# A change to a kernel

A Trainium2 kernel in raw Bass. Each change is traced through the code before it is run; then its result is given, and at the end why.

## The kernel

This version passes the check below. Parts that the changes do not touch are left out, as marked.

~~~python
import numpy as np
import concourse.bass as bass
from concourse import mybir
from contextlib import ExitStack
F32, BF16, I32 = mybir.dt.float32, mybir.dt.bfloat16, mybir.dt.int32
ALU, ACT, AX = mybir.AluOpType, mybir.ActivationFunctionType, mybir.AxisListType
P = 128
def build_program(nc, x, src, dst, edge_weight, Ws, bs, aw, ab, Wq, Wk, Wv, Wo, bo, ln1_g, ln1_b, W1, b1, W2, b2,
                  ln2_g, ln2_b, W_fx, b_fx, W_x, b_x, W_slice, b_slice, W_q, W_k, W_v, W_out, b_out,
                  temperature, out):
    N, D = x.shape
    NE = src.shape[0]
    HG, _, DG = Ws.shape
    DEPTH, FF = b1.shape
    HM = 8
    DH = D // HM
    HF = temperature.shape[1]
    DF = W_slice.shape[0]
    G = W_slice.shape[1]
    SL = HF * G
    PAIRS = HF // 2
    R = 125
    NT = N // R
    assert NT * R == N and DF == 64 and G == 64 and DH == 32 and D == 256 and FF == 1024
    GT = 4
    groups = [(t, min(GT, NT - t)) for t in range(0, NT, GT)]
    NGR = len(groups)
    KC = D // P
    FB = FF // P
    QKV = 3 * D
    SCALE_MIX = float(DH) ** -0.25
    SCALE_FFN = float(DF) ** -0.5
    LAST = DEPTH - 1
    tiles = lambda s: groups[s][1]
    cols_of = lambda s: groups[s][1] * R
    pairs = lambda s: groups[s][1] // 2
    ER = 125
    EC = NE // ER
    assert ER * EC == NE
    HALF = -(-EC // 2)
    TE = 4
    TH = TE // 2
    BLK, HB = TE * P, TH * P
    NB = -(-((NE + NT * (HB - 1)) // HB) // 2)
    NH = 2 * NB
    SLOTS = NB * TE
    ROW = HG * DG + HG
    WF = ROW + HG
    TJ = next(j for j in range(1, NH + 1) if NH % j == 0 and NH // j <= P)
    TP = NH // TJ
    RC = -(-SLOTS // P)
    COUNT_STEP = 4 + NT // 2 + 3
    HALF_STEPS = NT // 4 + 1
    SORT_STEPS = COUNT_STEP + 1 + 2 * HALF_STEPS
    stages = []
    def put(us, stage, *at):
        stages.append(((stage, *at), us))
    def feed_forward_up(l, s):
        put(1.05 * tiles(s) / GT, "h2_t", l, s)
        for f in range(FB):
            put(1.7 * tiles(s) / GT, "up", l, s, f)
    def feed_forward_down(l, s, i):
        for h in range(2):
            put(1.75, "down", l, s, i, h)
    def attend(l, s, i):
        put(1.8, "attend", l, s, i)
    def keys(l, s):
        put(1.05 * tiles(s) / GT, "h1_t", l, s)
        put(3.5 * tiles(s) / GT, "keys", l, s)
    def queries(l, s):
        for i in range(pairs(s)):
            put(1.8, "queries", l, s, i)
    def turn(stage, l, s):
        put(1.05 * tiles(s) / GT, stage, l, s)
    def context(l, s):
        put(3.7 * tiles(s) / GT, "context", l, s)
    now = lambda: sum(us for _, us in stages)
    END, PRE = NGR - 1, NGR - 2
    def last_groups(l):
        queries(l, PRE)
        context(l, PRE)
        keys(l, END)
        put(0.0, "q_norm", l, PRE)
        queries(l, END)
        turn("q_t", l, PRE)
        turn("ek_t", l, END)
        context(l, END)
        put(12.0, "finish", l)
        put(0.0, "q_norm", l, END)
        turn("q_t", l, END)
    for s in range(NGR):
        put(1.05, "x_t", s)
        if s >= 2:
            turn("ek_t", 0, s - 2)
        if s >= 1:
            put(1.05, "h1_t", 0, s - 1)
        if s >= 2:
            context(0, s - 2)
        if s >= 1:
            put(3.5, "keys", 0, s - 1)
        if s >= 2:
            turn("q_t", 0, s - 2)
        if 1 <= s <= PRE:
            queries(0, s - 1)
        put(1.15 * tiles(s), "feats", s)
        if 1 <= s <= PRE:
            put(0.0, "q_norm", 0, s - 1)
    mixed = now()
    turn("ek_t", 0, PRE)
    last_groups(0)
    for l in range(DEPTH):
        for s in range(2):
            for i in range(pairs(s)):
                attend(l, s, i)
            put(0.0, "ln2", l, s) if s == 0 else None
        feed_forward_up(l, 0)
        put(0.0, "ln2", l, 1)
        for s in range(1, NGR + 1):
            if 2 <= s < NGR:
                attend(l, s, 0)
                if l < LAST:
                    put(0.0, "q_norm", l + 1, s - 2)
                    turn("ek_t", l + 1, s - 2)
                for i in range(1, pairs(s)):
                    attend(l, s, i)
                put(0.0, "ln2", l, s)
                if l < LAST:
                    context(l + 1, s - 2)
            for i in range(tiles(s - 1)):
                feed_forward_down(l, s - 1, i)
                if i == 0 and 2 <= s < NGR and l < LAST:
                    turn("q_t", l + 1, s - 2)
                if i == 0 and s == NGR and l < LAST:
                    turn("ek_t", l + 1, PRE)
            put(0.0, "h1" if l < LAST else "total", *((l, s - 1) if l < LAST else (s - 1,)))
            if s < NGR:
                feed_forward_up(l, s)
                if l < LAST:
                    keys(l + 1, s - 1)
                    if s < END:
                        queries(l + 1, s - 1)
        if l < LAST:
            last_groups(l + 1)
    added = now()
    beside = []
    at = 20.0
    for k in range(SORT_STEPS):
        beside.append((at, ("sort", k)))
        at += 16.0 if at < mixed else 7.5
        if k == COUNT_STEP + HALF_STEPS:
            sorted_half = at
    edges_at = sorted_half + 1.45 * EC + 10.0
    beside.append((edges_at, ("edges",)))
    beside.append((edges_at + 25.0, ("rows",)))
    OTHERS_US = {"context": lambda l, s: 0.9, "keys": lambda l, s: 2.2 * tiles(s) / GT, "queries": lambda *a: 1.4,
                 "q_norm": lambda l, s: 3.0 * tiles(s) / GT, "attend": lambda *a: 0.7, "up": lambda *a: 0.5,
                 "ln2": lambda l, s: 4.5 * tiles(s) / GT, "down": lambda *a: 0.2, "finish": lambda l: 12.0,
                 "h1": lambda l, s: 4.5 * tiles(s) / GT, "total": lambda s: 1.2 * tiles(s) / GT}
    spare, most, at, room = [], 0.0, 0.0, 0.0
    for item, us in stages:
        inside = edges_at + 45.0 <= at <= added - 20.0
        spare.append(most if inside else None)
        at += us
        if inside:
            room += us - (OTHERS_US[item[0]](*item[1:]) if item[0] in OTHERS_US else 0.0)
            most = max(most, room)
    apart = most / (NB + 4)
    blocks = []
    for k in range(NB + 4):
        blocks.append((k * apart, ("edge", k)))
        if 2 <= k <= NB + 1:
            blocks.append(((k + 0.5) * apart, ("edge_exp", k)))
    beside.append((added - 6.0, ("join", 0)))
    order, at = [], 0.0
    for (item, us), free in zip(stages, spare):
        while blocks and free is not None and blocks[0][0] <= free:
            order.append(blocks.pop(0)[1])
        whole = item[0] != "down" or item[3:] == (0, 0) or item[3] % 2 == 0 and item[4] == 0
        while beside and beside[0][0] <= at and (whole or beside[0][1] != ("sort", COUNT_STEP)):
            if beside[0][1] == ("join", 0):
                order += [block for _, block in blocks]
                blocks = []
            order.append(beside.pop(0)[1])
        order.append(item)
        at += us
    order += [item for _, item in beside]
    for s in range(NGR + 1):
        if s < NGR:
            order.append(("slice_logits", s))
        if s + 1 < NGR:
            order.append(("join", s + 1))
        if s >= 1:
            order.append(("slice_sums", s - 1))
        if s < NGR:
            order.append(("slice_norm", s))
    order.append(("tokens",))
    for s in range(NGR):
        order.append(("output", s))
    A_FILLS = {"setup": lambda *a: 1 + PAIRS, "x_t": lambda *a: KC, "ek_t": lambda l, s: pairs(s), "q_t": lambda *a: KC,
               "h1_t": lambda *a: KC, "keys": lambda *a: KC, "feats": lambda s: tiles(s), "finish": lambda *a: KC + 1,
               "h2_t": lambda *a: KC, "up": lambda *a: 1, "rows": lambda: 2 * -(-RC // 4), "slice_logits": lambda *a: KC,
               "slice_sums": lambda *a: PAIRS, "tokens": lambda: PAIRS + 6 + PAIRS // 2}
    V_FILLS = {"setup": lambda *a: PAIRS, "context": lambda *a: 1, "queries": lambda *a: 1, "attend": lambda *a: 1,
               "down": lambda l, s, i, h: i % 2 * h, "finish": lambda *a: 1,
               "slice_logits": lambda s: tiles(s), "slice_sums": lambda *a: PAIRS // 2,
               "tokens": lambda: PAIRS + 1, "output": lambda s: pairs(s)}
    a_at, v_at, na, nv = {}, {}, 0, 0
    for item in [("setup",), *order]:
        a_at[item], v_at[item] = na, nv
        na += A_FILLS[item[0]](*item[1:]) if item[0] in A_FILLS else 0
        nv += V_FILLS[item[0]](*item[1:]) if item[0] in V_FILLS else 0
        nv += item == ("sort", COUNT_STEP)
    dram = lambda name, shape, dt=F32: nc.dram_tensor(name, shape, dt, kind="Internal").ap()
    table_d = dram("gather_table", (N, ROW))
# ... lines 215 to 218 left out
    x_d = [dram(f"residual{i}", (N, D)) for i in range(2)]
    q_d = dram("queries", (NGR, P, KC * GT * R))
    sw_d = dram("slice_weights", (NGR, P, PAIRS * GT * R))
    bias_d = dram("bias_parts", (3, 2 * DEPTH * D + D), BF16)
    wls_d = dram("slice_logit_weights", (P, KC * SL))
    ctx = ExitStack()
    with ctx:
        sb = lambda name, shape, dt=F32: ctx.enter_context(nc.sbuf_tensor(name, shape, dt))
        sem = lambda name: ctx.enter_context(nc.semaphore(name))
# ... lines 228 to 234 left out
        BFEAT, BSL, BO = 0, WF, WF + SL
        B2 = BO + DEPTH * D
        BOUT = B2 + DEPTH * D
        NBIAS = BOUT + D
        bias3 = sb("bias3", [3, NBIAS], BF16)
        cols = sb("cols", [P, P])
        NLN = DEPTH * KC
        NCOL = 4 * NLN + DEPTH * FB + PAIRS
# ... lines 243 to 245 left out
        W1_sb = sb("W1_sb", [P, KC * FF])
        W2_sb = sb("W2_sb", [P, FB * D])
        xs = [sb(f"xs{i}", [R, GT * D]) for i in range(3)]
        h1b = [sb(f"h1_{i}", [R, GT * D]) for i in range(2)]
# ... lines 250 to 256 left out
        qT_in = sb("qT_in", [P, KC * GT * R])
        gT = sb("gT", [P, FB * GT * R])
        ACC = max(NT * ROW, 13000)
        acc = sb("acc", [P, ACC])
        arena = sb("arena", [P, max(3 * SLOTS + 4 * TE * ROW + 4 * TE * R + 4 * BLK // 2, 8448 + PAIRS * GT * R)])
        as3 = sb("as3", [P, NT * 3 * HG], BF16)
        awe = sb("awe", [P, HG])
# ... lines 264 to 273 left out
        bank_a = [ctx.enter_context(nc.psum_tensor(f"bank_a{i}", [P, 512], F32)) for i in range(3)]
        bank_v = [ctx.enter_context(nc.psum_tensor(f"bank_v{i}", [P, 512], F32)) for i in range(3)]
        bank_e = [ctx.enter_context(nc.psum_tensor(f"bank_e{i}", [P, 512], F32)) for i in range(2)]
        ps_sum = [b[0:R, 0:ROW] for b in bank_e]
        ps_as = bank_e[0][:, 272:272 + TE * 3 * HG]
        NA, NV = len(bank_a), len(bank_v)
        col_ln = lambda kind, l, c: cols[:, kind * NLN + l * KC + c:kind * NLN + l * KC + c + 1]
        col_b1 = lambda l, f: cols[:, 4 * NLN + l * FB + f:4 * NLN + l * FB + f + 1]
        bias_rows = lambda at, n: bias3[:, at:at + n]
        bc = lambda ap, shape: ap.to_broadcast(shape)
# ... lines 284 to 296 left out
        KB = DEPTH * D // P
        NFLAT = 2 * KB + KC
# ... lines 299 to 316 left out
        SA = 0
        def carve(n, rows=ER):
            nonlocal SA
            SA += n
            return acc[0:rows, SA - n:SA]
# ... lines 322 to 370 left out
        NSW = len(sw_in)
# ... lines 372 to 374 left out
        UT = gT[:, 0:KC * SL].rearrange("p (c g) -> p c g", c=KC)
# ... lines 376 to 401 left out
        a_full, a_done, v_full, v_done = sem("a_full"), sem("a_done"), sem("v_full"), sem("v_done")
# ... lines 403 to 408 left out
        q_set, k_diff, k_bias, kh_set = sem("q_set"), sem("k_diff"), sem("k_bias"), sem("kh_set")
# ... lines 410 to 413 left out
        q_exp, k_alpha, w_relu, w_exp, sw_exp, lg_exp = (sem("q_exp"), sem("k_alpha"), sem("w_relu"), sem("w_exp"),
                                                         sem("sw_exp"), sem("lg_exp"))
        nth = lambda p, s: NGR * p + s + 1
# ... lines 417 to 424 left out
        queries_end = lambda l, s: v_end("queries", l, s, pairs(s) - 1)
        down_end = lambda l, s: v_end("down", l, s, tiles(s) - 1, 1)
# ... lines 427 to 441 left out
        def _(e):
            def load_x(p, s, source):
                slot, _ = x_loaded(p, s)
                if use(p, s) >= 3:
                    before = divmod(use(p, s) - 3, NGR)
                    if before[0] <= DEPTH:
                        e.wait_ge(*x_stored(*before))
                    else:
                        e.wait_ge(join_set, before[1] + 1)
                    if before[0] < DEPTH:
                        e.wait_ge(h1_set, nth(*before))
                e.dma_start(tiles_of(x_of(p, s), s), node_rows(source, s)).then_inc(slot, 16)
            def store_x(p, s, d):
                slot, _ = x_stored(p, s)
                e.dma_start(node_rows(d, s), tiles_of(x_of(p, s), s)).then_inc(slot, 16)
            def load_rows(d_sem, to, of, c):
                e.dma_start(to.rearrange("p (c n) -> p c n", c=c), of.rearrange("(c p) n -> p c n", p=P))\
                    .then_inc(d_sem, 16)
            def load_qkv(l):
                for j, a in enumerate((Wq, Wk, Wv)):
                    e.dma_start(weights(l)[:, :, j * D:(j + 1) * D], a[l].rearrange("(c p) n -> p c n", p=P))\
                        .then_inc(d_wqkv[l % 2], 16)
            def fetch_x(l, s):
                e.wait_ge(*x_stored(l, s))
                load_x(l + 1, s, x_d[l % 2])
            def load_xo(s):
                e.dma_start(tiles_of(xo, s), node_rows(x, s)).then_inc(d_xo, 16)
            def fetch_sw(s):
                n, k = cols_of(s), s % NSW
                if s < NSW:
                    e.wait_ge(d_sw, 16 * NGR)
                    e.wait_ge(v_done, v_end("slice_sums", NGR - 1))
                else:
                    e.wait_ge(v_done, v_end("output", s - NSW))
                e.dma_start(by_pair(sw_in[k])[:, :, 0:n], by_pair(sw_d[s])[:, :, 0:n]).then_inc(d_swin[k], 16)
# ... lines 477 to 509 left out
            for stage, *at in order:
# ... lines 511 to 529 left out
                elif stage == "q_t":
                    l, s = at
                    e.wait_ge(a_done, a_end("q_t", l, s))
                    if l:
                        e.wait_ge(*q_loaded(l - 1, s))
# ... lines 535 to 562 left out
                elif stage == "finish":
                    l, = at
                    if l == LAST:
                        e.wait_ge(a_done, a_end("finish", LAST))
                        e.wait_ge(d_wls, 16)
                        e.dma_start(wls, wls_d).then_inc(d_wls_in, 16)
                        load_xo(0)
                elif stage == "h2_t" and at[1] == 0:
                    l, _ = at
                    if l < LAST:
                        e.wait_ge(a_done, a_end("finish", l))
                        load_rows(d_wo, Wo_sb[:, :], Wo[l + 1], KC)
                        if l:
                            load_qkv(l + 1)
                elif stage == "down" and at[2:] == [0, 0]:
# ... lines 578 to 582 left out
                    if s == END and l < LAST:
                        e.wait_ge(a_done, a_end("up", l, NGR - 1, FB - 1))
                        load_rows(d_w1, W1_sb[:, :], W1[l + 1], KC)
                elif stage == "h1":
# ... lines 587 to 608 left out
                elif stage == "tokens":
                    e.wait_ge(a_done, a_end("up", LAST, NGR - 1, FB - 1))
                    load_rows(d_wfx, W1_sb[:, 0:KC * SL], W_fx, KC)
                    e.wait_ge(v_done, down_end(LAST, NGR - 1))
                    load_rows(d_wout, W2_sb[:, 0:PAIRS * D], W_out, PAIRS)
                    e.dma_start(bfx, b_fx.partition_broadcast(P)).then_inc(d_bfx, 16)
                    e.wait_ge(wbd_zero, 1)
                    for j, a in enumerate((W_q, W_k, W_v)):
                        for i in range(2):
                            e.dma_start(Wo_sb[i * 64:(i + 1) * 64, j * P + i * 64:j * P + (i + 1) * 64], a)\
# ... lines 619 to 627 left out
            for i in range(3):
                e.wait_ge(d_out[i], 16 * sum(use(DEPTH + 2, s) % 3 == i for s in range(NGR)))
        @block.gpsimd
        def _(e):
            steps = 0
            def step(instruction):
                nonlocal steps
                instruction.then_inc(p_step, 1)
                steps += 1
                e.wait_ge(p_step, steps)
            def normalise(s):
                X, stats = by_tile(x_of(0, s)[:, :]), st_x[s % 2]
                e.wait_ge(x_stat, s + 1)
                for i in range(tiles(s)):
                    o = e.tensor_scalar(X[:, i, :], X[:, i, :], stats[0:R, 32 + 2 * i:33 + 2 * i],
                                        stats[0:R, 56 + i:57 + i], ALU.subtract, ALU.mult)
                o.then_inc(x_norm, 1)
            def gather(j):
                for i in range(TE):
                    e.indirect_dma_start(g_of(j)[:, i, :], None, table_d,
                                         bass.IndirectOffsetOnAxis(ap=rec[:, TE * j + i, 0:1].bitcast(I32), axis=0))\
                        .then_inc(d_g[j % 4], 16)
# ... lines 650 to 661 left out
            for stage, *at in order:
# ... lines 663 to 671 left out
                elif stage == "sort" and at[0] in (COUNT_STEP + HALF_STEPS, COUNT_STEP + 2 * HALF_STEPS):
# ... lines 673 to 675 left out
                    for f in range((h - 1) * HALF, min(EC, h * HALF)):
                        e.indirect_dma_start(rec_d, bass.IndirectOffsetOnAxis(ap=pos_i[:, f:f + 1], axis=0),
                                             r3[:, f, :], None).then_inc(d_rec, 16)
                elif stage == "edges":
                    e.wait_ge(d_recload, 16)
                    e.wait_ge(d_table, 16 * NGR)
                    for j in range(min(4, NB)):
                        gather(j)
                elif stage == "edge" and 4 <= at[0] < NB:
                    e.wait_ge(e_full[1], at[0] - 3)
                    gather(at[0])
        @block.scalar
        def _(e):
            def full(n):
                e.wait_ge(a_full, n + 1)
                return bank_a[n % NA]
            def evict(n, to, of, func=ACT.Copy, **k):
                e.activation(to, of, func, **k).then_inc(a_done, 1)
            def transposed(n, to, nt, affine=None):
                for c in range(KC):
                    b = full(n + c)
                    o = to[:, c * GT * R:c * GT * R + nt * R]
                    if affine:
                        evict(n + c, o, b[:, 0:nt * R], ACT.Identity, scale=affine[0](c), bias=affine[1](c))
                    else:
                        evict(n + c, o, b[:, 0:nt * R])
            def fetch_q(l, s):
                e.wait_ge(d_q, q_stored(l, s))
                if s == 1:
                    e.wait_ge(v_done, queries_end(l, PRE))
                elif (l, s) == (LAST, 3):
                    e.wait_ge(d_q, q_stored(LAST, END))
                elif s == 2:
                    e.wait_ge(v_done, attend_end(l, 0))
                elif s:
                    e.wait_ge(v_done, attend_end(l, s - 2 if l == LAST else s - 1))
                elif l:
                    e.wait_ge(v_done, attend_end(l - 1, END))
                e.dma_start(by_chunk(qT_of(l, s)[:, :])[:, :, 0:cols_of(s)], q_rows(s))\
                    .then_inc(q_loaded(l, s)[0], 16)
# ... lines 716 to 719 left out
                b = full(n + 1 + q)
                evict(n + 1 + q, wxT[:, q, :], b[:, 0:D])
            for item in order:
                stage, *at = item
                n = a_at[item]
                if stage == "x_t":
                    transposed(n, hT2, tiles(at[0]))
                elif stage == "feats":
                    s, = at
                    if s:
                        e.wait_ge(d_table, 16 * s)
                        e.wait_ge(asf_set, s)
                    for i in range(tiles(s)):
                        b = full(n + i)
                        evict(n + i, fv[:, i, :], b[0:R, 0:WF])
                elif stage == "h1_t":
                    l, s = at
                    transposed(n, h1T_of(s), tiles(s), (lambda c: col_ln(0, l, c), lambda c: col_ln(1, l, c)))
                    if s == END:
                        fetch_q(l, 1)
                elif stage == "down" and at[2:] == [0, 0]:
                    l, s = at[:2]
                    if l < LAST and 1 <= s <= PRE:
                        fetch_q(*((l, s + 2) if s < PRE else (l + 1, 0)))
                    elif l == LAST and 1 <= s and s + 3 < NGR:
                        fetch_q(l, s + 3)
                elif stage == "h2_t":
                    l, s = at
                    if s == 0:
                        fetch_q(l, 2)
                        if l == LAST:
                            fetch_q(l, 3)
                    transposed(n, hT2, tiles(s), (lambda c: col_ln(2, l, c), lambda c: col_ln(3, l, c)))
                elif stage == "queries" and at[2] == pairs(at[1]) - 1:
                    l, s, _ = at
                    o = qn_of(s)[:, 0:tiles(s) * D]
                    e.wait_ge(v_done, queries_end(l, s))
                    e.activation(o, o, ACT.Exp, scale=SCALE_MIX).then_inc(q_exp, 1)
                elif stage == "keys":
                    l, s = at
                    if s:
                        e.wait_ge(k_diff, (NGR - 1) * l + s)
                        e.activation(kstate["al"], kstate["al"], ACT.Exp, scale=SCALE_MIX).then_inc(k_alpha, 1)
                    e.wait_ge(k_bias, nth(l, s))
                    for c in range(KC):
                        b = full(n + c)
                        evict(n + c, ekT[:, c * GT * R:c * GT * R + cols_of(s)], b[:, 0:cols_of(s)], ACT.Exp,
                              bias=kstate["nb"][:, c:c + 1], scale=SCALE_MIX, accum_out=kstate["sg"][:, c:c + 1])
                elif stage == "ek_t":
                    l, s = at
                    for i in range(pairs(s)):
                        b = full(n + i)
                        evict(n + i, ek[:, 2 * i * D:(2 * i + 2) * D], b[0:R, :])
                elif stage == "q_t":
                    l, s = at
                    if nth(l, s) > 1:
                        e.wait_ge(d_q, 16 * (nth(l, s) - 1))
                    transposed(n, qT_out, tiles(s))
                    if (l, s) == (0, 4):
                        fetch_q(0, 0)
                elif stage == "finish":
                    l, = at
                    for k in range(KC):
                        b = full(n + k)
                        evict(n + k, khT[:, k * D:(k + 1) * D], b[:, 0:D], ACT.Identity, scale=col_ln(0, l, k),
                              bias=col_ln(1, l, k))
                    b = full(n + KC)
                    evict(n + KC, M_sb[:, :], b[:, 0:KC * D])
                elif stage == "up":
                    l, s, f = at
                    b = full(n)
                    evict(n, gT[:, f * GT * R:f * GT * R + cols_of(s)], b[:, 0:cols_of(s)], ACT.Gelu, bias=col_b1(l, f))
                elif stage == "rows":
                    for to in (rowsT, ewT):
                        for i in range(0, RC, 4):
                            b, k = full(n), min(4, RC - i)
                            if i + k == RC:
                                k -= 1
                                e.activation(to[0:rest, whole, :], b[0:rest, k * P:(k + 1) * P], ACT.Copy)
                            evict(n, to[:, i:i + k, :], b[:, 0:k * P].rearrange("p (c n) -> p c n", n=P))
                            n += 1
                elif stage == "edge":
                    k, = at
                    if k == 0:
                        e.wait_ge(d_rows, 16 * 8)
                    for j in (range(2) if k == 0 else range(k + 1, min(k + 2, NB))):
                        if j >= 4:
                            e.wait_ge(e_full[0], j - 3)
                        e.dma_start(ohT_ring[j % 4][0:R, :], row_numbers(j)).then_inc(rows_in(j)[0], 16)
                        e.dma_start(ohT_ring[j % 4][R:P, :], weight_parts(j)).then_inc(rows_in(j)[0], 16)
                elif stage == "edge_exp":
                    j = at[0] - 2
                    e.wait_ge(sc_set, j + 1)
                    e.activation(sc_of(j), sc_of(j), ACT.Relu).then_inc(w_relu, 1)
                    e.wait_ge(w_relu, j + 1)
                    e.activation(g_of(j)[:, :, HG * DG:ROW], sc_of(j).rearrange("p (t h) -> p t h", h=HG), ACT.Exp,
                                 scale=-1.0 / 20.0).then_inc(w_exp, 1)
                elif stage == "slice_logits":
                    s, = at
                    o = sws[s % 2][:, 0:tiles(s) * SL]
                    transposed(n, hT1, tiles(s))
# ... lines 821 to 830 left out
                elif stage == "tokens":
# ... lines 832 to 834 left out
                    n += PAIRS
                    for i, to in enumerate((tokT, qTs, kTs, vs)):
                        b = full(n + i)
                        evict(n + i, to, b[:, :])
                    e.wait_ge(lg_set, 1)
                    e.activation(lg, lg, ACT.Exp, scale=SCALE_FFN).then_inc(lg_exp, 1)
                    for i, to in enumerate((pT, osT)):
                        b = full(n + 4 + i)
                        evict(n + 4 + i, to, b[:, :])
# ... lines 844 to 847 left out
        def _(e):
            steps = 0
            def step(instruction):
                nonlocal steps
                instruction.then_inc(v_step, 1)
                steps += 1
                e.wait_ge(v_step, steps)
            def full(n):
                e.wait_ge(v_full, n + 1)
                return bank_v[n % NV]
            def statistics(X, nt, stats):
                for i in range(nt):
                    o = e.bn_stats(stats[0:R, 6 * i:6 * i + 6], X[:, i, :])
                step(o)
                for i in range(nt):
                    o = e.bn_aggr(stats[0:R, 32 + 2 * i:34 + 2 * i], stats[0:R, 6 * i:6 * i + 6])
                step(o)
                mv = stats[0:R, 32:32 + 2 * nt].rearrange("p (t k) -> p k t", k=2)
                return rsqrt(stats[0:R, 56:56 + nt], mv[:, 1, :], nt)
            def rsqrt(y, var, nt):
                negh, a = nwt[0:R, 0:nt], nwt[0:R, 8:8 + nt]
                step(e.tensor_scalar(negh, var, 1e-5, -0.5, ALU.add, ALU.mult))
                step(e.tensor_scalar(y.bitcast(I32), negh.bitcast(I32), -0.5, 519526879.0, ALU.mult, ALU.add))
                for k in range(3):
                    step(e.tensor_tensor(a, y, y, ALU.mult))
                    step(e.tensor_tensor(a, a, negh, ALU.mult))
                    o = e.scalar_tensor_tensor(y, a, 1.5, y, ALU.add, ALU.mult)
                    if k < 2:
                        step(o)
                return o
            def normalise(X, to, nt):
                step(statistics(X, nt, st))
                for i in range(nt):
                    o = e.tensor_scalar(to[:, i, :], X[:, i, :], st[0:R, 32 + 2 * i:33 + 2 * i],
                                        st[0:R, 56 + i:57 + i], ALU.subtract, ALU.mult)
                return o
            def input_statistics(s):
                if s >= 2:
                    e.wait_ge(x_norm, s - 1)
                e.wait_ge(*x_loaded(0, s))
                nt, stats = tiles(s), st_x[s % 2]
                y, q, var = stats[0:R, 56:56 + nt], stats[0:R, 48:48 + nt], stats[0:R, 33:33 + 2 * nt:2]
                statistics(by_tile(x_of(0, s)[:, :]), nt, stats).then_inc(x_stat, 1)
                e.wait_ge(x_stat, s + 1)
                step(e.tensor_tensor(q, y, y, ALU.mult))
                step(e.tensor_tensor(q, q, var, ALU.mult))
                step(rsqrt(stats[0:R, 60:60 + nt], q, nt))
            def sort_step(k):
                LOG = EC.bit_length()
                SHIFT, NPAIR = 1 << LOG, NT // 2
# ... lines 898 to 900 left out
                if k == 1:
                    e.wait_ge(d_edges, 48)
                    step(e.tensor_copy(srcf, src_i))
                    step(e.tensor_scalar(bucket, srcf, 1.0 / R, None, ALU.mult))
                    step(e.tensor_copy(pos_i, bucket))
                    step(e.tensor_copy(bucket, pos_i))
# ... lines 907 to 916 left out
                elif k == 3:
                    step(e.tensor_scalar(pos_i, bucket, 1.0, None, ALU.mult))
                    step(e.tensor_scalar(odd_i, pos_i, 1, None, ALU.bitwise_and))
                    step(e.tensor_scalar(pos_i, pos_i, 1, None, ALU.logical_shift_right))
                    step(e.tensor_copy(pair, pos_i))
                    step(e.tensor_scalar(weight, odd_i, float(SHIFT - 1), 1.0, ALU.mult, ALU.add))
# ... lines 923 to 962 left out
                elif k > COUNT_STEP:
# ... lines 964 to 968 left out
                    if at == HALF_STEPS - 1:
                        hi = low[:, h]
                        step(e.tensor_tensor(rank[:, h], rank[:, h], offs[:, h], ALU.add))
                        step(e.tensor_copy(pos_i[:, h], rank[:, h]))
                        step(e.tensor_scalar(hi, pos_i[:, h], 7, None, ALU.logical_shift_right))
                        step(e.tensor_scalar(pos_i[:, h], pos_i[:, h], P - 1, None, ALU.bitwise_and))
                        e.scalar_tensor_tensor(pos_i[:, h], pos_i[:, h], float(SLOTS), hi, ALU.mult, ALU.add)\
                            .then_inc(pos_set, 1)
            def weigh(j):
                g = g_of(j)
                gf = g[:, :, 0:HG * DG].rearrange("p t (h o) -> p t h o", h=HG)
                e.wait_ge(w_exp, j + 1)
                e.tensor_tensor(gf, gf, bc(g[:, :, HG * DG:ROW].unsqueeze(3), [P, TE, HG, DG]), ALU.mult)\
                    .then_inc(p_set, 1)
            def one_hot(j):
                e.tensor_tensor(oh_ring[j % 4].rearrange("p (t r) -> p t r", t=TE),
                                bc(iota_row[:, :].unsqueeze(1), [P, TE, R]),
                                bc(rec[:, TE * j:TE * j + TE, 1:2], [P, TE, R]), ALU.is_equal).then_inc(oh_set, 1)
            def one_hot_T(j):
                e.wait_ge(*rows_in(j))
                e.tensor_scalar(ohT_ring[j % 4][0:R, :], ohT_ring[j % 4][0:R, :], iota_part[0:R, :], None, ALU.is_equal)\
                    .then_inc(ohT_set, 1)
            def scores(j):
                sc = sc_of(j).rearrange("p (t h) -> p t h", h=HG)
                e.wait_ge(*gathered(j))
                e.tensor_tensor(sc, sc, g_of(j)[:, :, HG * DG:ROW], ALU.add).then_inc(sc_set, 1)
# ... lines 995 to 1017 left out
            e.wait_ge(d_ws, 64)
            step(e.tensor_scalar(rtemp, rtemp, 0.1, 5.0, ALU.max, ALU.min))
            step(e.reciprocal(rtemp, rtemp))
            e.wait_ge(a_done, 1)
# ... lines 1022 to 1024 left out
            for q in range(PAIRS):
                b = full(n + q)
                for i in range(2):
                    h = 2 * q + i
                    to = braw[:, BSL + h * G:BSL + (h + 1) * G]
                    for c in range(KC):
                        e.tensor_scalar(wls_v[:, c, h * G:(h + 1) * G], b[:, c * P + i * G:c * P + (i + 1) * G],
                                        rtemp[:, h:h + 1], None, ALU.mult)
                    step(e.tensor_tensor(to, b[0:3, 256 + i * G:256 + (i + 1) * G], bsl_sb, ALU.add))
                    o = e.tensor_scalar(to, to, rtemp[0:3, h:h + 1], None, ALU.mult)
                o.then_inc(v_done, 1)
            pm = lambda i: part_mask[:, i:i + 1]
# ... lines 1037 to 1039 left out
            e.wait_ge(p_const, 1)
            step(e.tensor_scalar(braw, bhi, pm(0), None, ALU.mult))
            step(e.tensor_copy(bhi, bres))
            step(e.tensor_tensor(bres, bres, bhi, ALU.subtract))
# ... lines 1044 to 1051 left out
            for item in order:
                stage, *at = item
                n = v_at[item]
                if stage == "x_t":
                    s, = at
                    if s + 1 < NGR:
                        input_statistics(s + 1)
                elif stage == "feats":
                    s, = at
                    X, to = by_tile(x_of(0, s)[:, :]), by_tile(h1_of(0, s)[:, :])
                    e.wait_ge(x_norm, s + 1)
                    for i in range(tiles(s)):
                        o = e.tensor_scalar(to[:, i, :], X[:, i, :], st_x[s % 2][0:R, 60 + i:61 + i], None, ALU.mult)
                    o.then_inc(h1_set, 1)
                    e.wait_ge(a_done, a_end("feats", s))
                    t0 = groups[s][0]
                    e.tensor_copy(asf[:, t0 * HG:(t0 + tiles(s)) * HG].rearrange("p (t h) -> p t h", h=HG),
                                  fv[:, 0:tiles(s), ROW:WF]).then_inc(asf_set, 1)
                elif stage == "keys":
                    l, s = at
                    m, mg, al = kstate["m"], kstate["mg"], kstate["al"]
                    na = a_at[item]
                    for c in range(KC):
                        e.wait_ge(a_full, na + c + 1)
                        o = e.tensor_reduce(mg[:, c:c + 1], bank_a[(na + c) % NA][:, 0:cols_of(s)], AX.X, ALU.max)
                    step(o)
                    if s == 0:
                        step(e.tensor_copy(m, mg))
                    else:
                        step(e.tensor_tensor(mg, mg, m, ALU.max))
                        e.tensor_tensor(al, m, mg, ALU.subtract).then_inc(k_diff, 1)
                        e.wait_ge(k_diff, (NGR - 1) * l + s)
                        step(e.tensor_copy(m, mg))
                    e.tensor_scalar(kstate["nb"], m, -SCALE_MIX, None, ALU.mult).then_inc(k_bias, 1)
                elif stage == "queries":
                    l, s, i = at
                    b = full(n)
                    bv = b[0:R, :].rearrange("p (a d) -> p a d", d=DH)
                    mx = qst[0:R, 2 * i * HM:(2 * i + 2) * HM]
                    if i == 0 and nth(l, s) > 1:
                        e.wait_ge(q_set, nth(l, s) - 1)
                    step(e.tensor_reduce(mx, bv, AX.X, ALU.max))
                    e.tensor_tensor(qn_of(s)[:, 2 * i * D:(2 * i + 2) * D].rearrange("p (a d) -> p a d", d=DH), bv,
                                    bc(mx.unsqueeze(2), [R, 2 * HM, DH]), ALU.subtract).then_inc(v_done, 1)
                elif stage == "q_norm":
                    l, s = at
                    qa = qn_of(s)[:, 0:tiles(s) * D].rearrange("p (a d) -> p a d", d=DH)
                    sm = qst[0:R, 0:tiles(s) * HM]
                    e.wait_ge(q_exp, nth(l, s))
                    step(e.tensor_reduce(sm, qa, AX.X, ALU.add))
                    step(e.reciprocal(sm, sm))
                    e.tensor_tensor(qa, qa, bc(sm.unsqueeze(2), [R, tiles(s) * HM, DH]), ALU.mult).then_inc(q_set, 1)
                elif stage == "context":
                    l, s = at
                    e.wait_ge(a_done, a_end("keys", l, s))
                    if s == 0:
                        e.tensor_copy(kstate["s"], kstate["sg"])
                    else:
                        e.wait_ge(k_alpha, (NGR - 1) * l + s)
                        step(e.tensor_tensor(kstate["s"], kstate["s"], kstate["al"], ALU.mult))
                        e.tensor_tensor(kstate["s"], kstate["s"], kstate["sg"], ALU.add)
                    b = full(n)
                    if s == 0:
                        e.tensor_copy(kh[:, :], b[:, :]).then_inc(v_done, 1)
                    else:
                        for c in range(KC):
                            o = e.scalar_tensor_tensor(kh[:, c * D:(c + 1) * D], kh[:, c * D:(c + 1) * D],
                                                       kstate["al"][:, c:c + 1], b[:, c * D:(c + 1) * D], ALU.mult,
                                                       ALU.add)
                        o.then_inc(v_done, 1)
                elif stage == "finish":
                    l, = at
                    rs = kst[:, 12:14]
                    e.wait_ge(v_done, v_end("context", l, END))
                    step(e.reciprocal(rs, kstate["s"]))
                    for c in range(KC):
                        o = e.tensor_scalar(kh[:, c * D:(c + 1) * D], kh[:, c * D:(c + 1) * D], rs[:, c:c + 1], None,
                                            ALU.mult)
                    o.then_inc(kh_set, 1)
# ... lines 1131 to 1133 left out
                    o.then_inc(v_done, 1)
                elif stage == "attend":
                    l, s, i = at
                    if i == 0:
                        e.wait_ge(*x_loaded(l + 1, s))
                    b, xa = full(n), x_of(l + 1, s)[:, 2 * i * D:(2 * i + 2) * D]
                    e.tensor_tensor(xa, b[0:R, :], xa, ALU.add).then_inc(v_done, 1)
                elif stage == "ln2":
                    l, s = at
                    if s == 1:
                        e.wait_ge(a_done, a_end("h2_t", l, 0))
                    e.wait_ge(v_done, attend_end(l, s))
                    normalise(by_tile(x_of(l + 1, s)[:, :]), by_tile(h2b[:, :]), tiles(s)).then_inc(h2_set, 1)
                elif stage == "down" and at[2] % 2 and at[3]:
                    l, s, i, _ = at
                    b, xa = full(n), x_of(l + 1, s)[:, (i - 1) * D:(i + 1) * D]
                    e.tensor_tensor(xa, b[0:R, :], xa, ALU.add).then_inc(v_done, 1)
                elif stage == "h1":
                    l, s = at
                    e.wait_ge(v_done, down_end(l, s))
# ... lines 1154 to 1182 left out
                elif stage == "edge":
# ... lines 1184 to 1187 left out
                    if k < 3:
                        a, b = (NT * ROW * i // 3 for i in (k, k + 1))
                        step(e.memset(acc[0:R, a:b], 0.0))
                    if 3 <= k <= NB + 2:
                        weigh(k - 3)
                    if k >= 2:
                        e.wait_ge(e_full[0], k - 1)
                    if 2 <= k <= NB + 1:
                        o = e.tensor_reduce(sc_of(k).rearrange("p (t h) -> p t h", h=HG),
                                            ps_as.rearrange("p (t k h) -> p t h k", t=TE, k=3), AX.X, ALU.add)
                        if k < 4:
                            o.then_inc(e_done[0], 1)
                    if k >= 4:
                        if k > NB + 2:
                            e.wait_ge(e_done[1], k - 4)
                        for h in range(2):
# ... lines 1204 to 1208 left out
                    elif k >= 2:
                        e.wait_ge(e_done[0], k - 1)
                    if 2 <= k <= NB + 1:
                        scores(k - 2)
                    if k < NB:
                        one_hot(k)
                        one_hot_T(k)
                    if 3 <= k <= NB + 2:
                        row_at = [e.value_load(tids[0:1, i:i + 1], min_val=0, max_val=(NT - 1) * ROW)
                                  for i in (2 * (k - 3), 2 * (k - 3) + 1)]
                elif stage == "total":
                    s, = at
                    X, ov = tiles_of(x_of(DEPTH, s), s), tiles_of(xo, s)
                    e.wait_ge(d_xo, 16 * (s + 1))
                    e.wait_ge(v_done, down_end(LAST, s))
                    e.tensor_tensor(X, X, ov, ALU.add).then_inc(tot_set, 1)
                elif stage == "join":
# ... lines 1226 to 1229 left out
                    if s == 0:
                        e.wait_ge(e_done[1], NB)
                    step(e.reciprocal(gr, a[:, :, HG * DG:ROW]))
                    f = a[:, :, 0:HG * DG].rearrange("p t (h o) -> p t h o", h=HG)
# ... lines 1234 to 1300 left out
                elif stage == "output":
                    s, = at
                    t0 = groups[s][0]
                    X = x_of(DEPTH + 2, s)
# ... lines 1305 to 1312 left out
        def _(e):
            def into_a(n):
                if n >= NA:
                    e.wait_ge(a_done, n - NA + 1)
                return bank_a[n % NA]
            def into_v(n):
                if n >= NV:
                    e.wait_ge(v_done, n - NV + 1)
                return bank_v[n % NV]
            def transposed(n, X, nt):
                for c in range(KC):
                    b = into_a(n + c)
                    for i in range(nt):
                        o = e.transpose(b[:, i * R:(i + 1) * R], X[:, i, c * P:(c + 1) * P], ident[0:R, 0:R])
                    o.then_inc(a_full, 1)
# ... lines 1328 to 1346 left out
            for item in order:
# ... lines 1348 to 1353 left out
                elif stage == "h1_t":
                    l, s = at
                    e.wait_ge(h1_set, nth(l, s))
                    transposed(na, by_tile(h1_of(l, s)[:, :]), tiles(s))
                elif stage == "h2_t":
                    l, s = at
                    e.wait_ge(h2_set, nth(l, s))
                    transposed(na, by_tile(h2b[:, :]), tiles(s))
                elif stage == "feats":
# ... lines 1363 to 1384 left out
                elif stage == "keys":
# ... lines 1386 to 1389 left out
                    for c in range(KC):
                        b = into_a(na + c)
                        for k in range(KC):
                            if c == 0:
                                e.wait_ge(a_done, a_at[("h1_t", l, s)] + k + 1)
                            o = e.matmul(b[:, 0:n], W[:, k, D + c * P:D + (c + 1) * P], hv[:, k, 0:n], start=k == 0,
                                         stop=k == KC - 1)
                        o.then_inc(a_full, 1)
                elif stage == "ek_t":
                    l, s = at
                    kv = by_chunk(ekT[:, :])
                    e.wait_ge(a_done, a_end("keys", l, s))
                    for i in range(tiles(s)):
                        if i % 2 == 0:
# ... lines 1404 to 1409 left out
                elif stage == "q_t":
                    l, s = at
                    e.wait_ge(q_set, nth(l, s))
                    transposed(na, by_tile(qn_of(s)), tiles(s))
                elif stage == "context":
                    l, s = at
                    h1 = h1_of(l, s)
                    b = into_v(nv)
                    e.wait_ge(a_done, a_end("ek_t", l, s))
                    for c in range(KC):
                        for i in range(tiles(s)):
# ... lines 1421 to 1424 left out
                elif stage == "finish":
                    l, = at
                    W = weights(l)
# ... lines 1428 to 1452 left out
                elif stage == "attend":
                    l, s, p = at
                    qv = by_chunk(qT_of(l, s)[:, :])
                    if s == 0:
                        e.wait_ge(a_done, a_end("finish", l))
                    e.wait_ge(*q_loaded(l, s))
                    b = into_v(nv)
# ... lines 1460 to 1465 left out
                elif stage == "up":
# ... lines 1467 to 1471 left out
                    for k in range(KC):
                        if f == 0:
                            e.wait_ge(a_done, a_at[("h2_t", l, s)] + k + 1)
                        o = e.matmul(b[:, 0:n], W[:, k, f * P:(f + 1) * P], hv[:, k, 0:n], start=k == 0, stop=k == KC - 1)
                    o.then_inc(a_full, 1)
                elif stage == "down":
                    l, s, i, h = at
                    gv = gT[:, :].rearrange("p (f n) -> p f n", f=FB)
                    if i == 0 and h == 0:
                        e.wait_ge(a_done, a_end("up", l, s, FB - 1))
                        if s == 0:
                            e.wait_ge(d_w2, 16 * (l + 1))
# ... lines 1484 to 1537 left out
                elif stage == "slice_logits":
                    s, = at
                    hv = by_chunk(hT1[:, :])
                    e.wait_ge(h1_set, nth(DEPTH, s))
                    transposed(na, by_tile(h3[s % 3][:, :]), tiles(s))
                    if s == 0:
# ... lines 1544 to 1643 left out
_INS = ["x", "src", "dst", "edge_weight", "L0_gnn_Ws", "L0_gnn_bs", "L0_gnn_aw", "L0_gnn_ab", "L0_mix_Wq",
# ... lines 1645 to 1648 left out
def kernel(**inputs):
# ... lines 1650 to 1653 left out
    for name in _INS:
        a = np.ascontiguousarray(inputs[name])
        arrays[f"in_{name}"] = a
        args.append(nc.dram_tensor(f"in_{name}", a.shape, mybir.dt.from_np(a.dtype), kind="ExternalInput").ap())
    out = nc.dram_tensor("out_0", inputs["x"].shape, F32, kind="ExternalOutput").ap()
# ... lines 1659 to 1662 left out
~~~

## The check

Each version is built for the chip and then run in the instruction-level simulator with its race detector on. The run must end, and the outputs must be finite and agree with the reference within bounds. A version can fail by a data race, a semaphore race, a deadlock, NaN or inf, wrong values, a read of memory that it has not written, or a refusal by the build. The simulator fills memory that was never written with NaN and refuses most reads of bytes that still belong to an earlier tile.

## Change 1, to the kernel above

~~~diff
--- before.py
+++ after.py
@@ -79,32 +79,30 @@
     def last_groups(l):
         queries(l, PRE)
         context(l, PRE)
-        keys(l, END)
+        put(1.05 * tiles(END) / GT, "h1_t", l, END)
+        put(0.0, "q_exp", l, PRE)
+        put(3.5 * tiles(END) / GT, "keys", l, END)
+        queries(l, END)
         put(0.0, "q_norm", l, PRE)
-        queries(l, END)
+        turn("ek_t", l, END)
+        put(0.0, "q_exp", l, END)
+        context(l, END)
         turn("q_t", l, PRE)
-        turn("ek_t", l, END)
-        context(l, END)
         put(12.0, "finish", l)
-        put(0.0, "q_norm", l, END)
-        turn("q_t", l, END)
+    between = []
     for s in range(NGR):
         put(1.05, "x_t", s)
         if s >= 2:
             turn("ek_t", 0, s - 2)
-        if s >= 1:
-            put(1.05, "h1_t", 0, s - 1)
-        if s >= 2:
+            turn("q_t", 0, s - 2)
             context(0, s - 2)
         if s >= 1:
-            put(3.5, "keys", 0, s - 1)
-        if s >= 2:
-            turn("q_t", 0, s - 2)
+            keys(0, s - 1)
         if 1 <= s <= PRE:
             queries(0, s - 1)
+            put(0.0, "q_exp", 0, s - 1)
+            put(0.0, "q_norm", 0, s - 1)
         put(1.15 * tiles(s), "feats", s)
-        if 1 <= s <= PRE:
-            put(0.0, "q_norm", 0, s - 1)
     mixed = now()
     turn("ek_t", 0, PRE)
     last_groups(0)
@@ -112,9 +110,15 @@
         for s in range(2):
             for i in range(pairs(s)):
                 attend(l, s, i)
-            put(0.0, "ln2", l, s) if s == 0 else None
-        feed_forward_up(l, 0)
+            if s == 0:
+                put(0.0, "ln2", l, 0)
+        put(0.0, "q_norm", l, END)
+        put(1.05, "h2_t", l, 0)
+        turn("q_t", l, END)
+        between.append(len(stages))
         put(0.0, "ln2", l, 1)
+        for f in range(FB):
+            put(1.7, "up", l, 0, f)
         for s in range(1, NGR + 1):
             if 2 <= s < NGR:
                 attend(l, s, 0)
@@ -139,6 +143,8 @@
                     keys(l + 1, s - 1)
                     if s < END:
                         queries(l + 1, s - 1)
+                        put(0.0, "q_exp", l + 1, s - 1)
+        between.append(len(stages))
         if l < LAST:
             last_groups(l + 1)
     added = now()
@@ -152,19 +158,14 @@
     edges_at = sorted_half + 1.45 * EC + 10.0
     beside.append((edges_at, ("edges",)))
     beside.append((edges_at + 25.0, ("rows",)))
-    OTHERS_US = {"context": lambda l, s: 0.9, "keys": lambda l, s: 2.2 * tiles(s) / GT, "queries": lambda *a: 1.4,
-                 "q_norm": lambda l, s: 3.0 * tiles(s) / GT, "attend": lambda *a: 0.7, "up": lambda *a: 0.5,
-                 "ln2": lambda l, s: 4.5 * tiles(s) / GT, "down": lambda *a: 0.2, "finish": lambda l: 12.0,
-                 "h1": lambda l, s: 4.5 * tiles(s) / GT, "total": lambda s: 1.2 * tiles(s) / GT}
-    spare, most, at, room = [], 0.0, 0.0, 0.0
-    for item, us in stages:
-        inside = edges_at + 45.0 <= at <= added - 20.0
-        spare.append(most if inside else None)
+    spare, at, room = [], 0.0, 0.0
+    for i, (item, us) in enumerate(stages):
+        inside = edges_at + 45.0 <= at <= added - 20.0 and sum(b <= i for b in between) % 2 == 1
+        spare.append(room if inside else None)
         at += us
         if inside:
-            room += us - (OTHERS_US[item[0]](*item[1:]) if item[0] in OTHERS_US else 0.0)
-            most = max(most, room)
-    apart = most / (NB + 4)
+            room += us
+    apart = room / (NB + 4)
     blocks = []
     for k in range(NB + 4):
         blocks.append((k * apart, ("edge", k)))
@@ -747,11 +748,9 @@
                     l, s = at
                     if s == 0:
                         fetch_q(l, 2)
-                        if l == LAST:
-                            fetch_q(l, 3)
                     transposed(n, hT2, tiles(s), (lambda c: col_ln(2, l, c), lambda c: col_ln(3, l, c)))
-                elif stage == "queries" and at[2] == pairs(at[1]) - 1:
-                    l, s, _ = at
+                elif stage == "q_exp":
+                    l, s = at
                     o = qn_of(s)[:, 0:tiles(s) * D]
                     e.wait_ge(v_done, queries_end(l, s))
                     e.activation(o, o, ACT.Exp, scale=SCALE_MIX).then_inc(q_exp, 1)
@@ -787,6 +786,8 @@
                     evict(n + KC, M_sb[:, :], b[:, 0:KC * D])
                 elif stage == "up":
                     l, s, f = at
+                    if (l, s, f) == (LAST, 0, FB - 1):
+                        fetch_q(l, 3)
                     b = full(n)
                     evict(n, gT[:, f * GT * R:f * GT * R + cols_of(s)], b[:, 0:cols_of(s)], ACT.Gelu, bias=col_b1(l, f))
                 elif stage == "rows":
@@ -1088,8 +1089,9 @@
                     b = full(n)
                     bv = b[0:R, :].rearrange("p (a d) -> p a d", d=DH)
                     mx = qst[0:R, 2 * i * HM:(2 * i + 2) * HM]
-                    if i == 0 and nth(l, s) > 1:
-                        e.wait_ge(q_set, nth(l, s) - 1)
+                    last = nth(l, s) - (2 if s == END else 1)
+                    if i == 0 and last:
+                        e.wait_ge(q_set, last)
                     step(e.tensor_reduce(mx, bv, AX.X, ALU.max))
                     e.tensor_tensor(qn_of(s)[:, 2 * i * D:(2 * i + 2) * D].rearrange("p (a d) -> p a d", d=DH), bv,
                                     bc(mx.unsqueeze(2), [R, 2 * HM, DH]), ALU.subtract).then_inc(v_done, 1)
@@ -1097,6 +1099,8 @@
                     l, s = at
                     qa = qn_of(s)[:, 0:tiles(s) * D].rearrange("p (a d) -> p a d", d=DH)
                     sm = qst[0:R, 0:tiles(s) * HM]
+                    if s == PRE:
+                        e.wait_ge(v_done, queries_end(l, END))
                     e.wait_ge(q_exp, nth(l, s))
                     step(e.tensor_reduce(sm, qa, AX.X, ALU.add))
                     step(e.reciprocal(sm, sm))
~~~

### Trace

1. Hunks in order.
 - `last_groups`: splits `keys(l, END)` into `h1_t`, `q_exp(PRE)` and `keys`. It moves `queries(END)` ahead of `q_norm(PRE)` and `context(END)` ahead of `q_t(PRE)`, and removes `q_norm(END)` and `q_t(END)`. Touches `qst`, `qn_of`, `q_set`, `q_exp`, `bank_a`, `bank_v`.
 - First loop: `q_t(s-2)` goes before `context(s-2)`, `h1_t` directly before `keys`, `q_norm(s-1)` before `feats`.
 - Layer head: `q_norm(END)`, `h2_t(l,0)`, `q_t(END)`, `ln2(l,1)`, then eight `up`.
 - Later queries get a `q_exp` item.
 - Edge block placement: windows from `between`, and a plain `room`.
 - Scalar: `fetch_q(LAST,3)` moves from `h2_t` to `up(LAST,0,FB-1)`; the Exp moves to item `q_exp`.
 - Vector: `queries` waits `q_set` for `nth-2` at END; `q_norm(PRE)` gains a wait on `queries_end(l, END)`.

2. Does each `q_norm` have exactly one `q_exp` before it? Layer 0: s=1 gives `q_exp(0,0)`, a middle trip gives s-1, and s=PRE gives `q_exp(0,PRE-1)`. `last_groups` adds PRE and END, so there are NGR in all. Layers above 0: the guard `if s < END` gives 0..PRE-1, and `last_groups` gives the other two. Counts rise by one in `nth` order. `q_norm(l,s)` waits `q_exp >= nth(l,s)`. The count is right.

3. Which `q_set` counts exist when queries wait? With an example NGR=8: `queries(0,6)` has nth 7 and waits 6, which is `q_norm(0,5)`, issued on the trip s=6. `queries(0,7)` has nth 8 and waits 8-2=6, also met by `q_norm(0,5)`. `queries(1,0)` has nth 9 and waits 8, which is `q_norm(0,7)`, now placed after the attends of groups 0 and 1 and before that point. Keeping 7 at END would have stuck the vector queue; the line `last = nth(l, s) - (2 if s == END else 1)` prevents that.

4. Can `queries(END)` overwrite `qst` maxima while `queries(PRE)` still reads them? The old `q_set` wait covered this. On the vector queue, `context(PRE)` and `keys(END)` lie between, and both contain `step(...)` calls that wait for a later vector instruction. The Trainium skill (PSUM page) gives a strict FIFO queue. `normalise` likewise steps only the last of several operations. The write after the read is therefore behind a completed later operation.

5. Can `q_norm(PRE)` overwrite the maxima of `queries(END)` with `sm`? Both use `qst` from column 0. The new `e.wait_ge(v_done, queries_end(l, END))` completes the last reader before `step(e.tensor_reduce(sm, ...))`. Then `q_norm(END)` reuses `sm` after `context(END)` and `finish`, whose steps come after the final multiply of PRE.

6. Is `qn_of(END)` free when `queries(END)` writes it? The definition of `qn_of` is left out. With two buffers by parity, the last reader is `q_t(PRE-1)` on TensorE. That item runs at trip s=END, ahead of `last_groups`, in both kinds of layer. `full(n)` waits for the queries matmul issued after those transposes, and matmuls complete in program order. `queries(l+1,0)` likewise follows `q_t(l,END)`. The longer life of `qn_of(END)` now spans `ln2(l,0)`, which writes `h2b`; whether those alias is in unprinted lines.

7. Does `last_groups` contain a cycle? ScalarE: `h1_t(END)`, `fetch_q(l,1)`, `q_exp(PRE)`, `keys`, `ek_t`, `q_exp(END)`, `q_t(PRE)`, `finish`. VectorE: `queries(PRE)`, `context(PRE)`, `keys`, `queries(END)`, `q_norm(PRE)`, `context(END)`, `finish`. TensorE follows the same items. `fetch_q(l,1)` needs `queries_end(l, PRE)`, which comes earlier on VectorE. `q_exp(PRE)` needs the same. `keys` needs `k_bias`, which needs `a_full` from matmuls that need only the `h1_t` evictions. `q_t(PRE)` needs `q_set`, which needs `q_exp(PRE)`. Every wait points backwards in one common order. Banks wait `n - NA + 1` and `n - NV + 1` in the same order, since `a_at` and `v_at` are recomputed from `order`.

8. Key state: does moving `context(s-2)` or `keys(s-1)` expose `sg` or `al`? `context(s-2)` still precedes `keys(s-1)`. ScalarE writes `al` and `sg` only after `k_diff`, which VectorE increments after `context`. `ekT` is overwritten only after matmuls queued behind `ek_t(s-2)`. No change in protection.

9. `h2_t(l,0)`, `q_t(END)`, `ln2(l,1)`: `ln2` waits `a_end("h2_t", l, 0)` before writing `h2b`. `up` f=0 waits `a_at[("h2_t", l, s)] + k + 1`, still correct with `q_t` evictions in between. `q_t(END)` needs `q_norm(END)`, which VectorE has placed before `ln2(l,1)`. Its eviction waits `d_q >= 16*(nth-1)`, met by the PRE store.

10. `fetch_q(LAST,3)` waits `q_stored(LAST, END)`. At its old place in `h2_t`, before `q_t(END)`, it would have blocked. At `up(LAST,0,FB-1)` it follows the `q_t(END)` evictions, and Sync stores after `a_end("q_t", l, s)`. Sync's printed stages before that, `finish` and `h2_t`, wait only on `finish` evictions and `d_wls`. This closes.

11. `if (l, s) == (0, 4): fetch_q(0, 0)` is unchanged, but its item may have moved. With NGR=5, `q_t(0,4)` is the END item, now behind `h2_t(0,0)`. TensorE's `attend(0,0,0)` waits `q_loaded(0,0)`, `h2_t` waits for attend, and ScalarE would reach the fetch only after `h2_t`: a hang. With NGR=6, item 4 is PRE and stays inside `last_groups`, before `finish`; with NGR of 7 or more it is in the first loop. N is not printed. The code writes END and PRE, or `NGR - 1` and `NGR - 2`, where it means them, so a literal 4 reads as an interior group, but this is not proved.

12. Edge blocks: `between` gets two entries per layer, so odd parity covers `ln2(l,1)` to the end of the down groups. Block times are at most `room`, and leftovers are flushed before `("join", 0)`. The relative order `edge`, `edge_exp` is kept. The items sit at the same place on all queues, so `e_full`, `e_done` and ring counts are unchanged. `OTHERS_US` and `most` have no printed reader left.

13. First loop: `q_norm(0,s-1)` before `feats(s)` needs `q_exp(0,s-1)`, which ScalarE also issues before `feats(s)`. `q_t(0,s-2)` before `context(s-2)` needs only `q_norm` of the previous trip. No cycle.

14. Weighing: the riskiest certain-to-execute change is the `qst` reuse by `q_norm(PRE)` after `queries(END)`, closed by `e.wait_ge(v_done, queries_end(l, END))`. The remaining doubts are the size NGR=5 in step 11, a hang if true, and the unprinted aliasing of `qn_of`. The printed waits all match the new order, so the forecast is a pass with moderate confidence.

Verdict before the run: it passes the check (chance of passing: 66 in 100).

### Result

The version passed the check. It also gave the right result on a Trainium2 chip.

## Why change 1 passed

A near version deadlocked:

~~~text
DeadlockException: Deadlock detected!
simulate(): machine quiescent with 9 timeline(s) still parked — deadlock:
  Core 0: ACT waits for SP, SP waits for ACT.
  Core 0: ACT is stuck at I-9105 (DMACopy, kernel.py:715): d_q (Sem132) is 816 and must be >= 832. SP I-614 (DMACopy, kernel.py:536) would add 16, but comes 1 instruction after I-613, where SP is stuck.
  Core 0: SP is stuck at I-613 (EventSemaphore, just before kernel.py:536): a_done (Sem154) is 897 and must be >= 901. ACT I-9107 (Activation, kernel.py:694) would add 1, but comes 1 instruction after I-9105, where ACT is stuck; 221 more instructions would add to it.
[cut]
~~~

From that version to this one:

~~~diff
--- before.py
+++ after.py
@@ -749,6 +749,4 @@
                     if s == 0:
                         fetch_q(l, 2)
-                        if l == LAST:
-                            fetch_q(l, 3)
                     transposed(n, hT2, tiles(s), (lambda c: col_ln(2, l, c), lambda c: col_ln(3, l, c)))
                 elif stage == "q_exp":
@@ -789,4 +787,6 @@
                 elif stage == "up":
                     l, s, f = at
+                    if (l, s, f) == (LAST, 0, FB - 1):
+                        fetch_q(l, 3)
                     b = full(n)
                     evict(n, gT[:, f * GT * R:f * GT * R + cols_of(s)], b[:, 0:cols_of(s)], ACT.Gelu, bias=col_b1(l, f))
~~~

The weakest place is the last layer's early fetch of queries. Hunk 2 puts `h2_t(l, 0)` ahead of `turn("q_t", l, END)`, while `fetch_q(LAST, 3)` waits for `q_stored(LAST, END)`. That store comes from SP, which first waits for `a_end("q_t", l, s)`, the evictions ACT makes in `q_t(LAST, END)`.

The near version kept the fetch inside `h2_t`, before `transposed`. ACT was stuck at its DMACopy with `d_q` at 816, needing 832. SP was stuck with `a_done` at 897, needing 901. With KC = 2, the four missing increments are likely two `h2_t` evictions and two `q_t` evictions, all behind the blocked fetch. The message names the cycle; tying it to this item is read from the differing lines.

The passing version fetches under `if (l, s, f) == (LAST, 0, FB - 1):`. By then ACT has issued the `h2_t` and `q_t(END)` evictions, so SP's condition can be met and its store can land. The rule is from the code and the message: a wait in a queue must not depend on work placed later in that same queue.

The move of `queries(END)` ahead of `q_norm(PRE)` holds through the `nth - 2` wait and the new wait on `queries_end(l, END)`.

The trace in hindsight. Step 10 decided it: it named the old place of `fetch_q(LAST, 3)` as blocking and followed the new place to the store. Two steps overstate.

Step 8: "writes `al` and `sg` only after `k_diff`". For s = 0 the code skips `k_diff`, and `sg` is guarded by `k_bias`.

Step 13: "needs only `q_norm` of the previous trip". The eviction also waits for `d_q >= 16 * (nth(l, s) - 1)` when `nth(l, s) > 1`.

Neither changes the outcome. Step 11 left NGR = 5 open. If `q_stored` is 16 times `nth`, as `q_t` suggests, 832 gives NGR × DEPTH = 52, which excludes 5 and 6; the pass settles that doubt too. Step 6 rested on left-out lines for `qn_of`; no race was reported.

To carry over. When stages are reordered, list every wait that sits inside a moved stage, such as a prefetch, and check that the work it waits for does not stand later on the same queue, even through another engine's store.
